# A change to a kernel

A Trainium2 kernel in raw Bass. Each change is traced through the code before it is run; then its result is given, and at the end why.

## The inputs

From the reference program:

~~~python
kernel_name = 'mk_hybrid_d1_jaxref_r8_2f8aec'
~~~

The reference program's inputs, by name, type and shape:

~~~text
L0_attn_a_x: float32 [16, 512, 128]
L0_attn_a_ln_gamma: float32 [128]
L0_attn_a_ln_beta: float32 [128]
L0_attn_a_W_qkv: float32 [128, 384]
L0_attn_a_b_qkv: float32 [384]
L0_attn_a_W_proj: float32 [128, 128]
L0_attn_a_b_proj: float32 [128]
L0_attn_b_Wq: float32 [128, 128]
L0_attn_b_Wk: float32 [128, 128]
L0_attn_b_Wv: float32 [128, 128]
L0_attn_b_Wo: float32 [128, 128]
L0_ffn_macro_w: float32 [128, 4]
L0_ffn_micro_w: float32 [4, 128, 2]
L0_ffn_gate_w: float32 [8, 128, 256]
L0_ffn_up_w: float32 [8, 128, 256]
L0_ffn_down_w: float32 [8, 256, 128]
~~~

## The kernel

This version passes the check below. Parts that the changes do not touch are left out, as marked.

~~~python
from contextlib import ExitStack
import concourse.bass as bass
from concourse import mybir
P = 128
NB, SEQ, D = 16, 512, 128
HEADS, HD = 16, 8
TPB = SEQ // P
NT = NB * TPB
HG = 4
NG = NB * HEADS // HG
VW = P // HG
EXPERTS, FF, RG = 8, 256, 4
# ... lines 13 to 19 left out
REPEATS = [3, 2, 1]
MROW = 64
# ... lines 22 to 31 left out
def wait(eng, sem, value):
    if not isinstance(value, int) or value > 0:
        eng.wait_ge(sem, value)
# ... lines 35 to 53 left out
class Phase:
# ... lines 55 to 61 left out
    def __exit__(self, *a):
        if self.blocks:
            self.blocks.pop().__exit__(*a)
            if self.used and a[0] is None:
                with self.nc.Block() as clear:
                    @clear.sync
                    def _(sp):
                        for sem in self.used:
                            sp.sem_clear(sem)
        return self.ctx.__exit__(*a)
    def sb(self, name, shape, dt):
        return self.ctx.enter_context(self.nc.sbuf_tensor(f"{self.name}_{name}", shape, dt))
    def ps(self, name, shape, dt=F32):
        return self.ctx.enter_context(self.nc.psum_tensor(f"{self.name}_{name}", shape, dt))
    def sem(self, name):
        self.used.append(self.ctx.enter_context(self.nc.semaphore(f"{self.name}_{name}")))
        return self.used[-1]
    def software_sems(self, n):
        return [self.own_sems.pop() for _ in range(n)]
    def sems(self, name, n):
        return [self.sem(f"{name}{i}") for i in range(n)]
    def block(self):
        self.blocks.append(self.nc.Block())
        return self.blocks[-1].__enter__()
def load_constants(nc, name, loads):
    with Phase(nc, name) as ph:
        landed = ph.sem("landed")
        block = ph.block()
        @block.sync
        def _(sp):
            for dst, src in loads:
                sp.dma_start(dst, src).then_inc(landed, 16)
            sp.wait_ge(landed, 16 * len(loads))
def finish_stats(nc, name, stats, mean, rstd, twice):
    with Phase(nc, name) as ph:
        tmp = ph.sb("tmp", [P, NT], F32)
        var = ph.sb("var", [P, NT], F32)
        inner = ph.sb("inner", [P, 2, NT], F32)
        dve_step, var_ready, std_ready = ph.sem("dve_step"), ph.sem("var_ready"), ph.sem("std_ready")
        block = ph.block()
        @block.vector
        def _(dve):
            dve.tensor_tensor(tmp[:], stats[:, :, 1], stats[:, :, 4], ALU.subtract)
            dve.tensor_tensor(var[:], stats[:, :, 2], stats[:, :, 5], ALU.add)
            dve.tensor_tensor(mean[:], stats[:, :, 1], stats[:, :, 4], ALU.add).then_inc(dve_step, 1)
            dve.wait_ge(dve_step, 1)
            dve.tensor_tensor(tmp[:], tmp[:], tmp[:], ALU.mult)
            dve.tensor_scalar(var[:], var[:], 1.0 / D, None, ALU.mult)
            dve.tensor_scalar(mean[:], mean[:], 0.5, None, ALU.mult).then_inc(dve_step, 1)
            dve.wait_ge(dve_step, 2)
            dve.scalar_tensor_tensor(inner[:, 0], tmp[:], 0.25, var[:], ALU.mult, ALU.add).then_inc(dve_step, 1)
            dve.wait_ge(dve_step, 3)
            dve.tensor_scalar(var[:], inner[:, 0], EPS_LN, None, ALU.add).then_inc(var_ready, 1)
            dve.wait_ge(std_ready, 1)
            dve.reciprocal(rstd[:], tmp[:]).then_inc(dve_step, 1)
            if twice:
                dve.wait_ge(dve_step, 4)
                dve.tensor_tensor(inner[:, 1], rstd[:], rstd[:], ALU.mult).then_inc(dve_step, 1)
                dve.wait_ge(dve_step, 5)
                dve.tensor_tensor(inner[:, 0], inner[:, 0], inner[:, 1], ALU.mult).then_inc(dve_step, 1)
                dve.wait_ge(dve_step, 6)
                dve.tensor_scalar(var[:], inner[:, 0], EPS_LN, None, ALU.add).then_inc(var_ready, 1)
                dve.wait_ge(std_ready, 2)
                dve.reciprocal(inner[:, 1], tmp[:]).then_inc(dve_step, 1)
                dve.wait_ge(dve_step, 7)
                dve.tensor_tensor(rstd[:], rstd[:], inner[:, 1], ALU.mult)
        @block.scalar
        def _(act):
            for n in range(2 if twice else 1):
                act.wait_ge(var_ready, n + 1)
                act.activation(tmp[:], var[:], ACT.Sqrt).then_inc(std_ready, 1)
def project(nc, name, src, mean, rstd, w, scratch, identity, special):
    q_parts, k_parts, v_strips = scratch
    with Phase(nc, name) as ph:
        xn = ph.sb("xn", [P, 2, TPB, D], F32)
        xT = ph.sb("xT", [P, 2, SEQ], F32)
        parts = ph.sb("parts", [P, 2, 2, 3, KEYS], BF16)
        x_special = ph.sb("x_special", [P, 2, P], F32)
        rest = ph.sb("rest", [P, 2, 2, SEQ], F32)
        VT = TPB + 1 if special else TPB
        KW = KEYS if special else SEQ
        strips = ph.sb("strips", [P, 2, VT, HEADS, VW], F32)
        scaled = ph.sb("scaled", [P, P + 1], F32)
        p_xT = ph.ps("p_xT", [P, 2, SEQ])
        p_qk = ph.ps("p_qk", [P, 2, 2, SEQ])
        p_v = ph.ps("p_v", [P, 2, SEQ])
        setup = ph.sem("setup")
        xn_ready, xT_done, xT_ready = (ph.sems(n, 2) for n in ("xn_ready", "xT_done", "xT_ready"))
        qk_ready, v_ready = ph.sems("qk_ready", 2), ph.sems("v_ready", 2)
        hi_ready, rest_ready = ph.sems("hi_ready", 2), ph.sems("rest_ready", 2)
# ... lines 152 to 157 stand in the diff
        def _(dve):
            dve.memset(strips[:], 1.0)
            if special:
                dve.memset(x_special[:], 0.0)
                for u in range(2):
                    dve.memset(parts[:, u, 1, :, SEQ:KEYS], 0.0)
            dve.tensor_scalar(scaled[:, 0:P], w["q"][:], SCALE, None, ALU.mult)
            dve.tensor_scalar(scaled[:, P:P + 1], w["bq"][:], SCALE, None, ALU.mult).then_inc(setup, 1)
            dve.wait_ge(setup, 1)
            def front(i, u):
                b = 2 * i + u
                wait(dve, xT_done[u], i)
                for t in range(TPB):
                    tile = TPB * b + t
                    last = dve.tensor_scalar(xn[:, u, t, :], src[:, tile, :], mean[:, bass.ds(tile, 1)],
                                             rstd[:, bass.ds(tile, 1)], ALU.subtract, ALU.mult)
                last.then_inc(xn_ready[u], 1)
            def back(i, u):
                wait(dve, stored[u], 16 * n_stores * i)
                for z in range(2):
                    bias = scaled[:, P:P + 1] if z == 0 else w["bk"][:]
                    dve.wait_ge(hi_ready[u], 2 * i + z + 1)
                    wait(dve, lo_ready[u], 2 * i)
                    dve.scalar_tensor_tensor(rest[:, u, z, :], p_qk[:, u, z, :], bias, parts[:, u, z, 0, 0:SEQ],
                                             ALU.add, ALU.subtract).then_inc(rest_ready[u], 1)
                    dve.wait_ge(rest_ready[u], 2 * i + z + 1)
                    dve.tensor_copy(parts[:, u, z, 1, 0:SEQ], rest[:, u, z, :]).then_inc(mid_ready[u], 1)
                dve.wait_ge(v_ready[u], i + 1)
                if special:
                    dve.tensor_tensor(strips[:, u, TPB, :, 0:HD],
                                      p_xT[:, u, 0:P].rearrange("p (h d) -> p h d", h=HEADS),
                                      w["bv"][:].rearrange("p (h d) -> p h d", h=HEADS), ALU.add)
                dve.tensor_tensor(strips[:, u, 0:TPB, :, 0:HD],
                                  p_v[:, u, :].rearrange("p (t h d) -> p t h d", t=TPB, h=HEADS),
                                  w["bv"][:].rearrange("p (o h d) -> p o h d", o=1, h=HEADS)
                                  .to_broadcast([P, TPB, HEADS, HD]), ALU.add).then_inc(v_copied[u], 1)
            one_ahead(dve, front, back, NB // 2)
        @block.scalar
        def _(act):
            act.wait_ge(setup, 1)
            def front(i, u):
                act.wait_ge(xT_done[u], i + 1)
                wait(act, v_ready[u], i)
                act.activation(xT[:, u, :], p_xT[:, u, :], ACT.Identity, scale=w["gamma"][:],
                               bias=w["beta"][:]).then_inc(xT_ready[u], 1)
            def back(i, u):
                wait(act, stored[u], 16 * n_stores * i)
                for z in range(2):
                    bias = scaled[:, P:P + 1] if z == 0 else w["bk"][:]
                    act.wait_ge(qk_ready[u], 2 * i + z + 1)
                    act.activation(parts[:, u, z, 0, 0:SEQ], p_qk[:, u, z, :], ACT.Identity,
                                   bias=bias).then_inc(hi_ready[u], 1)
            one_ahead(act, front, back, NB // 2)
        @block.gpsimd
        def _(pool):
            pool.wait_ge(setup, 1)
            def step(i, u):
# ... lines 215 to 220 stand in the diff
                        last = pool.tensor_copy(x_special[:, u, c:c + n], xT[:, u, first:end:stride])
                        c += n
                    last.then_inc(x_special_ready[u], 1)
                wait(pool, stored[u], 16 * n_stores * i)
                for z in range(2):
                    pool.wait_ge(mid_ready[u], 2 * i + z + 1)
                    pool.tensor_tensor(parts[:, u, z, 2, 0:SEQ], rest[:, u, z, :], parts[:, u, z, 1, 0:SEQ],
# ... lines 228 to 233 stand in the diff
                        last = pool.tensor_copy(parts[:, u, 1, :, c:c + n], parts[:, u, 1, :, first:end:stride])
                        c += n
                    last.then_inc(k_special_ready[u], 1)
            in_turns(pool, step, NB // 2, 2)
        @block.tensor
        def _(pe):
            pe.wait_ge(setup, 1)
            def front(i, u):
                pe.wait_ge(xn_ready[u], i + 1)
                wait(pe, xT_ready[u], i)
                if special:
                    wait(pe, v_copied[u], i)
                for t in range(TPB):
                    last = pe.transpose(p_xT[:, u, t * P:(t + 1) * P], xn[:, u, t, :], identity[:])
                last.then_inc(xT_done[u], 1)
            def back(i, u):
                pe.wait_ge(xT_ready[u], i + 1)
                wait(pe, rest_ready[u], 2 * i)
                pe.matmul(p_qk[:, u, 0, :], scaled[:, 0:P], xT[:, u, :], start=True, stop=True)\
                    .then_inc(qk_ready[u], 1)
                pe.matmul(p_qk[:, u, 1, :], w["k"][:], xT[:, u, :], start=True, stop=True)\
                    .then_inc(qk_ready[u], 1)
                wait(pe, v_copied[u], i)
                if special:
                    pe.wait_ge(x_special_ready[u], i + 1)
                    pe.matmul(p_xT[:, u, 0:P], x_special[:, u, :], w["v"][:], start=True, stop=True)
                for t in range(TPB):
                    last = pe.matmul(p_v[:, u, t * P:(t + 1) * P], xT[:, u, t * P:(t + 1) * P], w["v"][:],
                                     start=True, stop=True)
                last.then_inc(v_ready[u], 1)
            one_ahead(pe, front, back, NB // 2)
        @block.sync
        def _(sp):
            q_by_seq = q_parts.rearrange("s (b g) r t -> s b (g r) t", g=HG)
            k_by_seq = k_parts.rearrange("s (b g) r t -> s b (g r) t", g=HG)
            v_by_seq = v_strips.rearrange("(b g) p t c -> b g p t c", g=HG)
# ... lines 270 to 278 stand in the diff
                for g in range(HG):
                    sp.dma_start(v_by_seq[b, g],
                                 strips[:, u, :, g * HG:(g + 1) * HG, :].rearrange("p t j c -> p t (j c)"))\
                        .then_inc(stored[u], 16)
            in_turns(sp, step, NB // 2, 2)
            for u in range(2):
                sp.wait_ge(stored[u], 16 * n_stores * (NB // 2))
def attend(nc, name, scratch, ctx_out, identity, identity_bf, masks, penalties):
    q_parts, k_parts, v_strips = scratch
    causal = masks is not None
    KW, VT = (KEYS, TPB + 1) if causal else (SEQ, TPB)
    def fixed(v):
        return causal and v >= HG // 2
    def passes(v):
        if fixed(v):
            return [[(TPB, 0, SEQ)], [(t, t * P, (t + 1) * P) for t in range(TPB)]]
        return [[(t, t * P if causal else 0, SEQ)] for t in range(TPB)]
    PASSES = [len(passes(v)) for v in range(HG)]
    with Phase(nc, name) as ph:
        NBUF, NP = 4, 8
# ... lines 299 to 305 stand in the diff
        none = ph.sb("none", [P, HG * TPB], F32)
        max_rows = ph.sb("max_rows", [P, NBUF, P], BF16)
        probs = ph.sb("probs", [P, NP, SEQ], F32)
        ctx_sb = ph.sb("ctx_sb", [P, SEQ], F32)
        den = ph.sb("den", [P, 2, TPB, HG], F32)
        p_max = ph.ps("p_max", [P, 2, 2, SEQ])
        p_sc = ph.ps("p_sc", [P, 2, SEQ])
        p_ctx = ph.ps("p_ctx", [P, SEQ])
# ... lines 314 to 320 stand in the diff
        rows_ready, rows_copied = ph.sem("rows_ready"), ph.sem("rows_copied")
# ... lines 322 to 328 stand in the diff
            return 4 * k + c + m, (c + m) % NBUF, k + (c + m) // NBUF
        def passes_before(k, c, m=0):
            n, v, use = at(k, c, m)
            return sum(PASSES) * use + sum(PASSES[0:v])
        def pipeline(eng, step, first=-3, last=NG):
            for n in range(first, 5):
                step(n // 4, n % 4)
            with eng.Fori(1, NB - 1) as k:
                for c in range(1, 5):
                    step(k, c)
            for n in range(NG - 3, last + 1):
                step(n // 4, n % 4)
        def inside(k, c, m):
# ... lines 342 to 362 stand in the diff
                col = TPB * j + 2 * half
                dve.wait_ge(max_scores, MAXU * n + m + 1)
                if causal and not fixed(v):
                    for r in range(2):
                        last = dve.tensor_reduce(neg_max[:, v, col + r:col + r + 1],
                                                 p_max[:, m % 2, r, 0:P * (2 * half + r + 1)], AX.X, ALU.max,
                                                 negate=True)
                else:
                    width = P + NSP if causal else SEQ
                    last = dve.tensor_reduce(neg_max[:, v, col:col + 2], p_max[:, m % 2, :, 0:width],
                                             AX.X, ALU.max, negate=True)
                last.then_inc(max_done, 1)
            def normalise(k, c):
                n, v, use = at(k, c, -1)
                turned = p_tr[:].rearrange("p (t j w) -> p t j w", t=TPB, j=HG)
                dve.wait_ge(ctx_turned, n + 1)
                dve.tensor_scalar(den[:, 0], turned[:, :, :, HD], EPS_DEN, None, ALU.max).then_inc(norm_step, 1)
                dve.wait_ge(norm_step, 2 * n + 1)
                dve.reciprocal(den[:, 1], den[:, 0]).then_inc(norm_step, 1)
                dve.wait_ge(norm_step, 2 * n + 2)
                dst = ctx_out[:].rearrange("p (b t) c -> p b t c", t=TPB)[:, use, :, v * HG * HD:(v + 1) * HG * HD]
                dve.tensor_tensor(dst.rearrange("p t (j d) -> p t j d", j=HG), turned[:, :, :, 0:HD],
                                  den[:, 1].rearrange("p t (j o) -> p t j o", o=1)
                                  .to_broadcast([P, TPB, HG, HD]), ALU.mult).then_inc(normalised, 1)
            def step(k, c):
                for m in range(MAXU):
                    if inside(k, c, 2):
                        reduce_unit(k, c, m)
                    if m == 5 and inside(k, c, -1):
                        normalise(k, c)
# ... lines 393 to 400 stand in the diff
                part = [max_parts[:, v, s * HG * TPB:(s + 1) * HG * TPB] for s in range(3)]
                pool.wait_ge(max_done, MAXU * (n + 1))
                pool.tensor_tensor(part[0], neg_max[:, v, :], none[:], ALU.subtract).then_inc(split_step, 1)
                pool.wait_ge(split_step, 4 * n + 1)
                pool.tensor_tensor(max_rest[:, v, :], neg_max[:, v, :], part[0], ALU.subtract)\
                    .then_inc(split_step, 1)
                pool.wait_ge(split_step, 4 * n + 2)
                pool.tensor_tensor(part[1], max_rest[:, v, :], none[:], ALU.subtract).then_inc(split_step, 1)
# ... lines 409 to 428 stand in the diff
                wait(act, ctx_turned, n)
                act.copy(ctx_sb[:], p_ctx[:]).then_inc(ctx_copied, 1)
            def step(k, c):
                n, v, _ = at(k, c)
                before = passes_before(k, c)
                for s in range(HG * len(passes(v))):
                    if inside(k, c, 0):
                        first, end = passes(v)[s // HG][0][1], passes(v)[s // HG][-1][2]
                        act.wait_ge(scores, HG * before + s + 1)
                        if s % HG == 0:
                            wait(act, products, before + s // HG - 1)
                        act.activation(probs[:, s % NP, first:end], p_sc[:, s % 2, first:end], ACT.Exp)\
# ... lines 441 to 448 stand in the diff
        @block.tensor
        def _(pe):
            def max_unit(k, c, m):
                n, v, use = at(k, c, 2)
# ... lines 453 to 458 stand in the diff
                    bank, q = p_max[:, m % 2, r], qs[v][:, j, qt * P:(qt + 1) * P]
                    if not causal:
                        last = pe.matmul(bank[:, 0:SEQ], q, ks[v][:, j, :], start=True, stop=True)
                    elif fixed(v):
                        pe.matmul(bank[:, 0:P], q, ks[v][:, j, qt * P:(qt + 1) * P], start=True, stop=False)
                        pe.matmul(bank[:, 0:P], identity_bf[:], masks[:, 0, (2 + qt) * P:(3 + qt) * P],
                                  start=False, stop=True)
                        last = pe.matmul(bank[:, P:P + NSP], q, ks[v][:, j, SEQ:SEQ + NSP], start=True, stop=True)
                    else:
                        near = max(0, qt - 1) * P
                        pe.matmul(bank[:, 0:(qt + 1) * P], q, ks[v][:, j, 0:(qt + 1) * P], start=True, stop=False)
                        last = pe.matmul(bank[:, near:(qt + 1) * P], identity_bf[:],
                                         masks[:, 0, near - (qt - 1) * P:2 * P], start=False, stop=True)
                last.then_inc(max_scores, 1)
            def score_unit(k, c, s):
# ... lines 474 to 480 stand in the diff
                    last = pe.matmul(p_sc[:, s % 2, first:end], ks[v][:, j, kt * P:(kt + 1) * P],
                                     qs[v][:, j, first:end], start=True, stop=not masked)
                    if masked:
                        near = min(end, first + 2 * P)
                        mask = (2 + kt) * P if fixed(v) else 0
                        last = pe.matmul(p_sc[:, s % 2, first:near], identity_bf[:],
# ... lines 487 to 494 stand in the diff
                for kt, first, end in passes(v)[number]:
                    for j in range(HG):
                        last = pe.matmul(p_ctx[VW * j:VW * (j + 1), first:end], vs[v][:, kt, j, :],
                                         probs[:, (HG * number + j) % NP, first:end], start=(number == 0),
                                         stop=(number == len(passes(v)) - 1 and end == SEQ))
                last.then_inc(products, 1)
            def turn_rows(k, c):
                n, v, _ = at(k, c, 1)
                pe.wait_ge(split_step, 4 * (n + 1))
                wait(pe, normalised, n - 2)
                pe.transpose(p_tr_bf[:, 0:P], max_parts[:, v, :], identity_bf[:]).then_inc(rows_ready, 1)
            def turn_ctx(k, c):
                n, _, _ = at(k, c, -1)
                pe.wait_ge(ctx_copied, n + 1)
                wait(pe, normalised, n)
                if inside(k, c, 1):
                    pe.wait_ge(rows_copied, n + 3)
# ... lines 512 to 518 stand in the diff
                    if inside(k, c, 0):
                        score_unit(k, c, s)
                    if s == 4 and inside(k, c, 1):
                        turn_rows(k, c)
                    if s % per_max == per_max - 1 and inside(k, c, 2):
                        max_unit(k, c, s // per_max)
                    if s == 1 and inside(k, c, -1):
                        value_products(k, c, len(passes((c - 1) % 4)) - 1, -1)
                    if s in (6, 10, 14) and inside(k, c, 0):
                        value_products(k, c, (s - 6) // 4)
                    if s == min(8, HG * number - 2) and inside(k, c, -1):
                        turn_ctx(k, c)
# ... lines 531 to 540 stand in the diff
                    sp.dma_start(qs[v][rows, :, :].rearrange("p j t -> p (j t)"),
                                 q_parts[part:part + 1, n].rearrange("s (d j) t -> s d (j t)", d=HD)
                                 .to_broadcast([times, HD, HG * SEQ])).then_inc(loaded[v], 16)
                    sp.dma_start(ks[v][rows, :, :].rearrange("p j t -> p (j t)"),
# ... lines 545 to 557 stand in the diff
        cx = ph.sb("cx", [P, 2, TPB, D], F32)
        cT = ph.sb("cT", [P, 2, SEQ], F32)
        y = ph.sb("y", [P, 2, TPB, D], F32)
        st = ph.sb("st", [P, 2, TPB, 6], F32)
        p_cT = ph.ps("p_cT", [P, 2, SEQ])
        p_y = ph.ps("p_y", [P, 2, TPB, D])
        copied, turned, cT_ready, y_ready, biased, added, kept, counted = (
            ph.sems(n, 2) for n in ("copied", "turned", "cT_ready", "y_ready", "biased", "added", "kept", "counted"))
        x_by_seq = x[:].rearrange("p (b t) d -> p b t d", t=TPB)
        ctx_by_seq = ctx_in[:].rearrange("p (b t) d -> p b t d", t=TPB)
        block = ph.block()
        @block.tensor
        def _(pe):
            def front(i, u):
                pe.wait_ge(copied[u], i + 1)
                wait(pe, cT_ready[u], i)
                for t in range(TPB):
                    last = pe.transpose(p_cT[:, u, t * P:(t + 1) * P], cx[:, u, t, :], identity[:])
                last.then_inc(turned[u], 1)
            def back(i, u):
                pe.wait_ge(cT_ready[u], i + 1)
                wait(pe, biased[u], i)
                for t in range(TPB):
                    last = pe.matmul(p_y[:, u, t, :], cT[:, u, t * P:(t + 1) * P], w["o"][:], start=True, stop=True)
                last.then_inc(y_ready[u], 1)
            one_ahead(pe, front, back, NB // 2)
        @block.scalar
        def _(act):
            def front(i, u):
                act.wait_ge(turned[u], i + 1)
                wait(act, y_ready[u], i)
                act.copy(cT[:, u, :], p_cT[:, u, :]).then_inc(cT_ready[u], 1)
            def back(i, u):
                act.wait_ge(added[u], i + 1)
                act.copy(x_by_seq[:, 2 * i + u], y[:, u]).then_inc(kept[u], 1)
            one_ahead(act, front, back, NB // 2)
        @block.vector
        def _(dve):
            def front(i, u):
                wait(dve, turned[u], i)
                dve.tensor_copy(cx[:, u], ctx_by_seq[:, 2 * i + u]).then_inc(copied[u], 1)
            def back(i, u):
                b = 2 * i + u
                dve.wait_ge(y_ready[u], i + 1)
                wait(dve, kept[u], i)
                dve.tensor_tensor(y[:, u], p_y[:, u],
                                  w["bo"][:].rearrange("p (o d) -> p o d", o=1).to_broadcast([P, TPB, D]),
                                  ALU.add).then_inc(biased[u], 1)
                dve.wait_ge(biased[u], i + 1)
                dve.tensor_tensor(y[:, u], x_by_seq[:, b], y[:, u], ALU.add).then_inc(added[u], 1)
                dve.wait_ge(added[u], i + 1)
                wait(dve, counted[u], 2 * i)
                for t in range(TPB):
                    last = dve.bn_stats(st[:, u, t, :], y[:, u, t, :])
                last.then_inc(counted[u], 1)
                dve.wait_ge(counted[u], 2 * i + 1)
                dve.tensor_copy(stats[:].rearrange("p (b t) s -> p b t s", t=TPB)[:, b], st[:, u])\
                   .then_inc(counted[u], 1)
            one_ahead(dve, front, back, NB // 2)
def route(nc, name, x, mean, rstd, w, identity, positions, weights, slot_group):
    NS = RG + EXPERTS
    with Phase(nc, name) as ph:
        xn = ph.sb("xn", [P, 2, TPB, D], F32)
        xT = ph.sb("xT", [P, 2, SEQ], F32)
        logits = ph.sb("logits", [P, NT, NS], F32)
        sig = ph.sb("sig", [P, NT, NS], F32)
        top = ph.sb("top", [P, NT], F32)
        top_w = ph.sb("top_w", [P, 2, NT], F32)
        taken = ph.sb("taken", [P, NT], F32)
        equal = ph.sb("equal", [P, NT, RG], F32)
        onehot = ph.sb("onehot", [P, NT, RG], F32)
        onehot_bf = ph.sb("onehot_bf", [P, NT, RG], BF16)
        chosen = ph.sb("chosen", [P, NT, RG, EPG], F32)
        micro = ph.sb("micro", [P, NT, EPG], F32)
        micro_sum = ph.sb("micro_sum", [P, NT], F32)
        counts = ph.sb("counts", [P, 3, NT, RG], F32)
        padded = ph.sb("padded", [P, RG], I32)
        starts = ph.sb("starts", [P, 2, RG], F32)
# ... lines 636 to 641 left out
        xn_ready, turned, xT_ready, log_ready, log_copied = (
            ph.sems(n, 2) for n in ("xn_ready", "turned", "xT_ready", "log_ready", "log_copied"))
        sig_ready, onehot_ready, rank_ready, dve_step = (
            ph.sem(n) for n in ("sig_ready", "onehot_ready", "rank_ready", "dve_step"))
# ... lines 646 to 749 left out
def scatter_rows(nc, name, x, mean, rstd, positions, weights, sorted_rows, clear):
    with Phase(nc, name) as ph:
        NR = 4
# ... lines 753 to 755 left out
        zeroed, cleared, begun = ph.sem("zeroed"), ph.sem("cleared"), ph.sem("begun")
        ready, written = ph.sems("ready", NR), ph.software_sems(NR)
        block = ph.block()
        if clear:
            @block.sync
            def _(sp):
                sp.wait_ge(zeroed, 1)
                flat = sorted_rows.rearrange("(q p s) c -> q p (s c)", q=4, p=P)
                for q in range(4):
                    sp.dma_start(flat[q], zero[:]).then_inc(cleared, 16)
# ... lines 766 to 778 left out
        def _(pool):
            if clear:
                pool.wait_ge(cleared, 16 * 4)
            def step(i, u):
                pool.wait_ge(ready[u], i + 1)
                pool.sem_inc(begun, 1)
# ... lines 785 to 789 left out
def experts(nc, name, sorted_rows, sorted_out, slot_group, w, identity):
    with Phase(nc, name) as ph:
        NR = 4
# ... lines 793 to 802 left out
        loaded, stored = ph.sems("loaded", NR), ph.software_sems(2)
        x_turned, xT_ready, gu_ready, silu_ready = (ph.sem(n) for n in ("x_turned", "xT_ready", "gu_ready", "silu_ready"))
        hidden_ready, h_turned, hT_ready, y_ready, y_copied = (
            ph.sem(n) for n in ("hidden_ready", "h_turned", "hT_ready", "y_ready", "y_copied"))
# ... lines 807 to 809 left out
        def pipeline(eng, body):
            body(0)
            with eng.Fori(1, SLOTS // NR - 1) as i:
                body(i)
            body(SLOTS // NR - 1)
        def steps(step):
            def body(i):
                for u in range(NR + 1 if isinstance(i, int) and i == SLOTS // NR - 1 else NR):
                    step(i, u)
            return body
        def first(s):
            return isinstance(s, int) and s == 0
        def last_slot(s):
            return isinstance(s, int) and s == SLOTS - 1
        def past(s):
            return isinstance(s, int) and s == SLOTS
        @block.sync
        def _(sp):
            def step(i, u):
# ... lines 829 to 831 left out
                wait(sp, hidden_ready, s - NR + 1)
                wait(sp, x_turned, s - NR + 1)
                sp.dma_start(rows[:, u, :], rows_by_slot[s]).then_inc(loaded[u], 16)
            pipeline(sp, steps(step))
        @block.scalar
        def _(act):
            def step(i, u):
                s = NR * i + u
                if not first(s):
# ... lines 841 to 847 left out
            pipeline(act, steps(step))
        @block.vector
        def _(dve):
# ... lines 851 to 854 left out
            def step(i, u):
                s = NR * i + u
                if first(s):
# ... lines 858 to 860 left out
                if not past(s):
                    dve.wait_ge(silu_ready, s + 1)
                    wait(dve, h_turned, s - 1)
                    for e in range(EPG):
                        last = dve.scalar_tensor_tensor(hidden[:, u % 2, e, :], act_g[:, u % 2, e, :],
# ... lines 866 to 868 left out
                if not first(s):
# ... lines 870 to 873 left out
            pipeline(dve, steps(step))
        @block.gpsimd
        def _(pool):
            def step(i, u):
                s = NR * i + u
                if not first(s):
                    pool.wait_ge(y_copied, s)
                    pool.dma_start(out_by_slot[s - 1], y[:, (u - 1) % 2, :]).then_inc(stored[(u - 1) % 2], 16)
            pipeline(pool, steps(step))
# ... lines 883 to 885 left out
        def _(pe):
            gu = w["gate_up"][:].rearrange("p (g e) f -> p g e f", g=RG)
            dn = w["down"][:].rearrange("p (g c) d -> p g c d", g=RG)
            def turn_x(s, v, i):
                pe.wait_ge(loaded[v], 16 * (i + 1))
# ... lines 891 to 896 left out
            def body(i):
                ends = isinstance(i, int) and i == SLOTS // NR - 1
                group = {u: pe.value_load(slot_group[0:1, bass.ds(NR * i + u, 1)], min_val=0, max_val=RG - 1)
                         for u in range(0 if first(i) else -1, NR)}
                for u in range(NR + 1 if ends else NR):
                    s = NR * i + u
                    if first(s):
# ... lines 904 to 908 left out
                    if not first(s):
# ... lines 910 to 920 left out
                    if not first(s):
# ... lines 922 to 927 left out
            pipeline(pe, body)
def gather_rows(nc, name, x, positions, sorted_out, stats):
    with Phase(nc, name) as ph:
        NR = 4
# ... lines 932 to 934 left out
        indexed, fetched, added = ph.sems("indexed", NR), ph.software_sems(NR), ph.sems("added", NR)
        counted, kept = ph.sems("counted", NR), ph.sems("kept", NR)
        begun = ph.sem("begun")
# ... lines 938 to 957 left out
        def _(pool):
            def step(i, u):
                pool.wait_ge(indexed[u], i + 1)
                wait(pool, kept[u], i)
                pool.sem_inc(begun, 1)
# ... lines 963 to 974 left out
def build(nc, a, out):
    with Phase(nc, "all") as ph:
        Phase.own_sems = [ph.sem(f"software_dma{i}") for i in range(2 * (4 + 2 + 4))]
# ... lines 978 to 980 left out
        before = ph.sb("before_f", [P, P], F32)
# ... lines 982 to 990 left out
        q_parts = nc.dram_tensor("q_parts", [3, NG, HG * HD, SEQ], BF16, kind="Internal").ap()
        sorted_rows = nc.dram_tensor("sorted_rows", [SLOTS * P, ROW], F32, kind="Internal").ap()
        sorted_out = nc.dram_tensor("sorted_out", [SLOTS * P, D], F32, kind="Internal").ap()
        scratch = [(q_parts, nc.dram_tensor(f"k_parts{z}", [3, NG, HG * HD, SEQ + z * P], BF16, kind="Internal").ap(),
                    nc.dram_tensor(f"v_strips{z}", [NG, P, TPB + z, HG * VW], F32, kind="Internal").ap())
# ... lines 996 to 1017 left out
        with Phase(nc, "load") as ld:
            x_landed, weights_landed = ld.sems("x_landed", 4), ld.sem("weights_landed")
            block = ld.block()
            @block.sync
            def _(sp):
                for q, (dst, src) in enumerate(loads[0:4]):
                    sp.dma_start(dst, src).then_inc(x_landed[q], 16)
                for dst, src in loads[4:]:
                    sp.dma_start(dst, src).then_inc(weights_landed, 16)
                sp.wait_ge(weights_landed, 16 * len(loads[4:]))
# ... lines 1028 to 1038 left out
                dve.tensor_copy(ffn["before"][:], before[:])
# ... lines 1040 to 1059 left out
        with Phase(nc, "m") as mk:
            masks = mk.sb("masks", [P, 2, (2 + TPB) * P], BF16)
            penalties = mk.sb("penalties", [P, 2, SEQ + KEYS], BF16)
            with Phase(nc, "mf") as mf:
                masks_f = mf.sb("masks_f", [P, 2, (2 + TPB) * P], F32)
                penalties_f = mf.sb("penalties_f", [P, 2, SEQ + KEYS], F32)
                masks_landed, penalties_landed = mf.sem("masks_landed"), mf.sem("penalties_landed")
                block = mf.block()
                @block.sync
                def _(sp):
                    sp.dma_start(masks_f[:], a["masks"]).then_inc(masks_landed, 16)
                    sp.dma_start(penalties_f[:], a["penalties"]).then_inc(penalties_landed, 16)
# ... lines 1072 to 1079 left out
        with Phase(nc, "out") as o:
            stored = o.sem("stored")
            block = o.block()
            @block.sync
            def _(sp):
                out_v = out.rearrange("b (t p) d -> p (b t) d", p=P)
                for q in range(4):
                    sp.dma_start(out_v[:, NT // 4 * q:NT // 4 * (q + 1), :], x[:, NT // 4 * q:NT // 4 * (q + 1), :]).then_inc(stored, 16)
                sp.wait_ge(stored, 16 * 4)
def shape_constants():
# ... lines 1090 to 1093 left out
    seen = [causal & ((i - j < STRIDE) | (j % STRIDE == i % STRIDE)),
            causal & ((j // STRIDE == i // STRIDE) | (j % STRIDE >= STRIDE - 1))]
    strided, fixed = (np.where(ok, 0.0, never).astype(np.float32) for ok in seen)
    masks = np.zeros((P, 2, (2 + TPB) * P), np.float32)
# ... lines 1098 to 1103 left out
    penalties = np.zeros((P, 2, SEQ + KEYS), np.float32)
    penalties[MROW:MROW + 3, :, SEQ:] = 1.0
    token = np.arange(SEQ)
    row = MROW + 3
# ... lines 1108 to 1113 left out
    row = MROW + 3
# ... lines 1115 to 1156 left out
~~~

## The check

Each version is built for the chip and then run in the instruction-level simulator with its race detector on. The run must end, and the outputs must be finite and agree with the reference within bounds. A version can fail by a data race, a semaphore race, a deadlock, NaN or inf, wrong values, a read of memory that it has not written, or a refusal by the build. The simulator fills memory that was never written with NaN and refuses most reads of bytes that still belong to an earlier tile.

## Change 1, to the kernel above

~~~diff
--- before.py
+++ after.py
@@ -152,6 +152,7 @@
         mid_ready, lo_ready, v_copied = ph.sems("mid_ready", 2), ph.sems("lo_ready", 2), ph.sems("v_copied", 2)
         x_special_ready, k_special_ready = ph.sems("x_special_ready", 2), ph.sems("k_special_ready", 2)
         stored = ph.sems("stored", 2)
+        waited = ph.sem("waited")
         n_stores = 6 + HG
         block = ph.block()
         @block.vector
@@ -215,6 +216,7 @@
                 if special:
                     pool.wait_ge(xT_ready[u], i + 1)
                     wait(pool, v_ready[u], i)
+                    pool.sem_inc(waited, 1)
                     c = 0
                     for first, end, stride in SPECIAL:
                         n = len(range(first, end, stride))
@@ -228,6 +230,7 @@
                                        ALU.subtract).then_inc(lo_ready[u], 1)
                 if special:
                     pool.wait_ge(lo_ready[u], 2 * i + 2)
+                    pool.sem_inc(waited, 1)
                     c = SEQ
                     for first, end, stride in SPECIAL:
                         n = len(range(first, end, stride))
@@ -270,9 +273,10 @@
             def step(i, u):
                 b = 2 * i + u
                 for z, dst, width in ((0, q_by_seq, SEQ), (1, k_by_seq, KW)):
-                    sp.wait_ge(lo_ready[u], 2 * i + z + 1)
                     if z == 1 and special:
                         sp.wait_ge(k_special_ready[u], i + 1)
+                    else:
+                        sp.wait_ge(lo_ready[u], 2 * i + z + 1)
                     for s in range(3):
                         sp.dma_start(dst[s, b], parts[:, u, z, s, 0:width]).then_inc(stored[u], 16)
                 sp.wait_ge(v_copied[u], i + 1)
@@ -299,7 +303,6 @@
         qs = [ph.sb(f"qs{v}", [P, HG, SEQ], BF16) for v in range(NBUF)]
         ks = [ph.sb(f"ks{v}", [P, HG, KW], BF16) for v in range(NBUF)]
         vs = [ph.sb(f"vs{v}", [P, VT, HG, VW], F32) for v in range(NBUF)]
-        zeros = ph.sb("zeros", [3, HG * SEQ], BF16)
         neg_max = ph.sb("neg_max", [P, NBUF, HG * TPB], F32)
         max_rest = ph.sb("max_rest", [P, NBUF, HG * TPB], F32)
         max_parts = ph.sb("max_parts", [P, NBUF, P], BF16)
@@ -314,7 +317,8 @@
         p_tr = ph.ps("p_tr", [P, SEQ])
         p_tr_bf = p_tr[:].bitcast(BF16)
         setup = ph.sem("setup")
-        loaded = ph.sems("loaded", NBUF)
+        loaded, v_loaded = ph.sems("loaded", NBUF), ph.sems("v_loaded", NBUF)
+        rows_cleared = ph.sem("rows_cleared")
         max_landed = ph.sems("max_landed", NBUF)
         max_scores, max_done = ph.sem("max_scores"), ph.sem("max_done")
         split_step, split_done = ph.sem("split_step"), ph.sem("split_done")
@@ -322,7 +326,7 @@
         scores, exps, products = ph.sem("scores"), ph.sem("exps"), ph.sem("products")
         ctx_copied, ctx_turned, normalised = ph.sem("ctx_copied"), ph.sem("ctx_turned"), ph.sem("normalised")
         norm_step = ph.sem("norm_step")
-        LOADS = 2 * len(REPEATS) + 2
+        LOADS = 2 * len(REPEATS)
         MAXU = 2 * HG
         block = ph.block()
         def at(k, c, m=0):
@@ -342,21 +346,19 @@
             return not isinstance(k, int) or 0 <= 4 * k + c + m < NG
         @block.vector
         def _(dve):
+            dve.memset(max_parts[:], 0.0)
+            dve.memset(none[:], 0.0)
             for v in range(NBUF):
                 dve.memset(qs[v][:], 0.0)
-                dve.memset(ks[v][:], 0.0)
-            dve.memset(zeros[:], 0.0)
-            dve.memset(max_parts[:], 0.0)
-            dve.memset(none[:], 0.0).then_inc(setup, 1)
-            dve.wait_ge(setup, 1)
-            for v in range(NBUF):
+                dve.memset(ks[v][:], 0.0).then_inc(setup, 1)
+                dve.wait_ge(setup, 2 * v + 1)
                 if causal:
                     for j in range(HG):
                         dve.tensor_copy(qs[v][MROW:P, j, :], penalties[MROW:P, v // 2, 0:SEQ])
                         last = dve.tensor_copy(ks[v][MROW:P, j, :], penalties[MROW:P, v // 2, SEQ:])
                 else:
                     last = dve.memset(ks[v][MROW:MROW + 3, :, :], 1.0)
-            last.then_inc(setup, 1)
+                last.then_inc(setup, 1)
             def reduce_unit(k, c, m):
                 n, v, _ = at(k, c, 2)
                 j, half = m // 2, m % 2
@@ -393,8 +395,15 @@
             pipeline(dve, step, first=-2)
         @block.gpsimd
         def _(pool):
-            pool.wait_ge(setup, 1)
             def step(k, c):
+                if inside(k, c, 3):
+                    n, v, _ = at(k, c, 3)
+                    if isinstance(k, int) and n < NBUF:
+                        pool.wait_ge(setup, 2 * v + 2)
+                    wait(pool, split_step, 4 * (n - 1))
+                    wait(pool, scores, HG * passes_before(k, c))
+                    pool.memset(qs[v][MROW:MROW + 3, :, :], 0.0).then_inc(rows_cleared, 1)
+                    pool.wait_ge(rows_cleared, n + 1)
                 if not inside(k, c, 2):
                     return
                 n, v, _ = at(k, c, 2)
@@ -409,20 +418,13 @@
                 pool.wait_ge(split_step, 4 * n + 3)
                 pool.tensor_tensor(part[2], max_rest[:, v, :], part[1], ALU.subtract)\
                     .then_inc(split_step, 1)
-            pipeline(pool, step, first=-2)
+            pipeline(pool, step, first=-3)
         @block.scalar
         def _(act):
             def copy_rows(k, c):
                 n, v, _ = at(k, c, 1)
                 act.wait_ge(rows_ready, n + 1)
                 act.copy(max_rows[:, v, :], p_tr_bf[:, 0:P]).then_inc(rows_copied, 1)
-            def move_rows(k, c):
-                n, v, _ = at(k, c, 1)
-                act.wait_ge(rows_copied, n + 1)
-                for part in range(3):
-                    act.dma_start(qs[v][MROW + part:MROW + part + 1, :, :].rearrange("p j (t c) -> p (j t) c", c=P),
-                                 max_rows[part * HG * TPB:(part + 1) * HG * TPB, v, :])\
-                        .then_inc(max_landed[v], 16)
             def copy_ctx(k, c):
                 n, _, _ = at(k, c, -1)
                 act.wait_ge(products, passes_before(k, c))
@@ -441,8 +443,6 @@
                             .then_inc(exps, 1)
                     if s == 5 and inside(k, c, 1):
                         copy_rows(k, c)
-                    if s == 6 and inside(k, c, 1):
-                        move_rows(k, c)
                     if s == 4 and inside(k, c, -1):
                         copy_ctx(k, c)
             pipeline(act, step, first=-1)
@@ -453,6 +453,7 @@
                 j, half = m // 2, m % 2
                 if m == 0:
                     pe.wait_ge(loaded[v], 16 * LOADS * (use + 1))
+                    pe.wait_ge(rows_cleared, n + 1)
                 wait(pe, max_done, MAXU * n + m - 1)
                 for r in range(2):
                     qt = 2 * half + r
@@ -474,7 +475,7 @@
                 n, v, use = at(k, c)
                 j = s % HG
                 if s == 0:
-                    pe.wait_ge(max_landed[v], 16 * 3 * (use + 1))
+                    pe.wait_ge(max_landed[v], 16 * (use + 1))
                 wait(pe, exps, HG * passes_before(k, c) + s - 1)
                 for kt, first, end in passes(v)[s // HG]:
                     masked = causal and kt < TPB
@@ -487,8 +488,10 @@
                                          masks[:, 1, mask:mask + near - first], start=False, stop=True)
                 last.then_inc(scores, 1)
             def value_products(k, c, number, m=0):
-                n, v, _ = at(k, c, m)
+                n, v, use = at(k, c, m)
                 before = passes_before(k, c, m)
+                if number == 0:
+                    pe.wait_ge(v_loaded[v], 16 * (use + 1))
                 pe.wait_ge(exps, HG * (before + number + 1))
                 if number == 0:
                     wait(pe, ctx_copied, n)
@@ -512,7 +515,6 @@
                 for t in range(TPB):
                     last = pe.transpose(p_tr[:, t * P:(t + 1) * P], ctx_sb[:, t * P:(t + 1) * P], identity[:])
                 last.then_inc(ctx_turned, 1)
-            pe.wait_ge(setup, 2)
             def step(k, c):
                 number, per_max = len(passes(c % 4)), HG * len(passes(c % 4)) // MAXU
                 for s in range(HG * number):
@@ -531,10 +533,16 @@
             pipeline(pe, step, first=-2)
         @block.sync
         def _(sp):
+            def move_rows(k, c):
+                n, v, _ = at(k, c, 1)
+                sp.wait_ge(rows_copied, n + 1)
+                sp.dma_start(qs[v][MROW:MROW + 3, :, :].rearrange("p j t -> p (j t)"),
+                             max_rows[0:3 * HG * TPB, v, :]).then_inc(max_landed[v], 16)
             def load(k, c):
                 n, v, _ = at(k, c, 3)
-                if inside(k, c, -1):
-                    wait(sp, products, passes_before(k, c))
+                if isinstance(k, int) and n < NBUF:
+                    sp.wait_ge(setup, 2 * v + 2)
+                wait(sp, scores, HG * passes_before(k, c))
                 r = 0
                 for part, times in enumerate(REPEATS):
                     rows = slice(HD * r, HD * (r + times))
@@ -545,13 +553,17 @@
                                  k_parts[0:times, n].rearrange("s (d j) t -> s d (j t)", d=HD))\
                         .then_inc(loaded[v], 16)
                     r += times
-                sp.dma_start(qs[v][MROW:MROW + 3, :, :].rearrange("p j t -> p (j t)"), zeros[:])\
-                    .then_inc(loaded[v], 16)
-                sp.dma_start(vs[v][:].rearrange("p t j c -> p t (j c)"), v_strips[n]).then_inc(loaded[v], 16)
-            sp.wait_ge(setup, 2)
+            def load_values(k, c):
+                n, v, _ = at(k, c, 3)
+                wait(sp, products, passes_before(k, c))
+                sp.dma_start(vs[v][:].rearrange("p t j c -> p t (j c)"), v_strips[n]).then_inc(v_loaded[v], 16)
             def step(k, c):
                 if inside(k, c, 3):
                     load(k, c)
+                if inside(k, c, 1):
+                    move_rows(k, c)
+                if inside(k, c, 3):
+                    load_values(k, c)
             pipeline(sp, step, first=-3)
 def attention_out(nc, name, x, ctx_in, w, identity, stats):
     with Phase(nc, name) as ph:
~~~

### Trace

1. The diff, in order.
 - `project`: new semaphore `waited`; two `pool.sem_inc(waited, 1)` under `if special`; the sync engine waits only for `k_special_ready[u]` before the z=1 stores when special.
 - `attend` allocation: `zeros` is removed; `v_loaded` (4) and `rows_cleared` (1) are new; `LOADS` goes from 8 to 6.
 - Vector setup: `setup` now steps twice per buffer, ending at 8.
 - Pool: a memset of `qs[v][64:67]` per unit, and the pipeline starts at -3.
 - Scalar: `move_rows` is removed.
 - PE: new waits on `rows_cleared`, `max_landed` (16 per use) and `v_loaded`; the `setup` wait is removed.
 - Sync: one `move_rows` DMA, loads wait on `scores`, and `load_values` is split off to wait on `products`.

2. `project`, stores at z=1. Could `parts[:, u, 1, 2]` be stored before it is written? Pool runs `pool.wait_ge(lo_ready[u], 2 * i + 2)` and only then issues the copies whose last increments `k_special_ready[u]`. The hi part precedes `rest_ready`, `mid_ready` and so `lo_ready`. The non-special case still waits `2 * i + z + 1`. Ordered.

3. `waited` has no waiter and reaches 2*16=32. It is incremented by Pool alone and cleared by the clearing block after the main block exits. `pool.sem_inc` is already used with `begun`. It cannot satisfy a foreign wait.

4. Vector setup. For v=0: memsets of `qs[0]` and `ks[0]`, `setup`=1, wait 1, fills, `setup`=2. For v=3: 7, wait 7, then 8. The constant `last.then_inc` now sits inside the loop, in both branches. `max_parts` and `none` are written before the first increment; the Trainium skill states that VectorE's queue is strict FIFO. The rewrite of rows 64 up over the memset is held by `dve.wait_ge(setup, 2 * v + 1)`.

5. Pool, first trips. Index -3 is step(-1, 1): `at(k, c, 3)` gives n=0, v=0, use=0. It waits `setup` 2; `split_step` target is -4 and `scores` target is negative (when causal, 4*(-12+4) = -32), both skipped. The memset makes `rows_cleared`=1, then it returns because -3+2 is outside. Index -2: n=1, `setup` 4, then the split of unit 0. Index -1: n=2, `setup` 6, `split_step`>=4, which the split of unit 0 gives. Index 0: n=3, `setup` 8. Indices 1 to 4 give n=4 to 7, whose slots were prepared already. `none` and `max_parts` are covered by the first `setup` wait.

6. Pool, middle trip, index i=8: n=11, v=3. Does the memset meet readers of unit 7? `scores` must reach HG times the passes of units 0 to 7, so all score matmuls of unit 7 are complete, and max matmuls of unit 7 precede them on PE, where the Trainium skill says matmuls complete in program order. The row DMA of unit 7 is ordered too, since PE waited on `max_landed` before those scores. `split_step` target 40 is met by units 0 to 9, the last being split at index 7. The memset is on partitions 64 to 66, in SBUF, all of one Q7 core; the loads touch rows 0 to 47. No overlap.

7. Readers of the cleared rows. `max_unit` at m==0 waits `rows_cleared` n+1. Units are cleared in order by one engine, so n+1 identifies the right clear. `ks[v]` constants reach PE through setup, the sync engine's `sp.wait_ge(setup, 2 * v + 2)`, the loads and `loaded[v]`. The removed PE `setup` wait is thereby replaced; `max_parts` reaches it through Pool and `split_step`.

8. Load counts. Three parts, one q and one k DMA each: 6, equal to `2 * len(REPEATS)`. `vs` has one DMA, awaited as 16*(use+1). The wait sits at `number == 0`; PE calls it with number 0 at s==6 in both 8-step and 16-step units, before the later passes. The late call at s==1 has number 1 or 3, behind the same wait.

9. Reuse of loaded buffers. `qs` and `ks` are read only by max and score matmuls, so the `scores` wait covers unit n-4. `vs` is read only by products; `wait(sp, products, passes_before(k, c))` at index n-3 covers units through n-4. Each semaphore therefore has only one use's DMAs outstanding, avoiding the shared-count hazard the Trainium skill describes under DMA.

10. The row DMA. Destination `[3, 2048]` bf16 is 6144 elements; source `max_rows[0:48, v, :]` is 48*128=6144. Destination element (part, j*512+t*128+c) meets source row part*16+j*4+t, column c, the same mapping as the three old DMAs. Is an unequal shape legal? The q load already pairs a 24 by 2048 destination with a 3 by 8 by 2048 source, so equal shapes are not demanded there; here, however, the split falls inside the row. Each side's own pattern steps partitions only in its leading dim, so the skill's rule on partition steps is met as written. A residual risk stays with the builder's handling of the pair.

11. Ordering of the row DMA. It waits `rows_copied` n+1, whose chain goes back through `rows_ready`, `split_step`, `max_done` and `max_scores` to the max matmuls of that unit, the last readers of zero rows, and through `rows_cleared` to the memset. Scores then wait `max_landed[v]` 16*(use+1). Rewriting `max_rows[:, v]` four units later comes through a PE `turn_rows` issued after PE's wait for the old landing. Closed by that wait.

12. Deadlock. Could the sync queue block on `move_rows` while holding what produces it? At sync index i-1: load(i+2) needs scores through i-2; move_rows(i) needs `turn_rows(i)` at PE index i-1, s==4, which needs split(i) from Pool index i-2. Before that point PE needs loaded(i+1) and rows_cleared(i+1), both from index i-2, and values(i-1), issued at i-4. The scalar copy at s==5 needs only scores of unit i-1. load_values(i+2) needs products through i-2, issued by PE at index i-1, s==1. PE index i, s==0 then has its landing. Pool at i-1 needs scores through i-2, and its split(i+1) follows PE's max units. No cycle.

13. Prologue and tail. Sync index -1: load(2), move_rows(0), values(2). PE index -1 turns rows of unit 0 at s==4 after max units 0 to 3 of unit 1, whose load was issued at sync index -2. Index 60 loads unit 63; index 62 moves rows of unit 63; later calls are gated by `inside`. The Pool tail has no memset past n=63. Every new DMA increment is awaited by PE, so the final clear is safe.

14. Space. `zeros` frees 4096 bytes per partition and five semaphores are added here, one in `project`. No PSUM change.

15. Weighing. No unordered access, count mismatch or cycle was found. The riskiest new access is the Pool memset of `qs[v][MROW:MROW + 3]`, closed before by `wait(pool, scores, HG * passes_before(k, c))` and after by `pe.wait_ge(rows_cleared, n + 1)`. The remaining doubt is the build's acceptance of the `[3, 2048]` from `[48, 128]` DMA. The forecast is a pass.

Verdict before the run: it passes the check (chance of passing: 84 in 100).

### Result

The version passed the check.

## Why change 1 passed

A near version failed with a data race:

~~~text
RaceCondition: Serialization hazard (Pool instruction with Q7 core 0 writing SBUF partitions 64-79 then Pool instruction with Q7 core 4 writing SBUF partitions 64-79): the earlier instruction is Pool instruction #39 and engine Pool is only synchronized with Pool instructions through #38 when the current instruction issues; two Q7 cores both reading, or both writing, the same 16 SBUF partitions at the same time can corrupt data and hang the Pool engine (seen on trn2 hardware). Make the Pool engine wait for the earlier instruction's completion before it issues the current one.
Earlier instruction:
[cut]
~~~

From that version to this one (the hunks that bear on the fault; 9 others are left out):

~~~diff
--- before.py
+++ after.py
@@ -393,9 +396,13 @@
         @block.gpsimd
         def _(pool):
-            pool.wait_ge(setup, 1)
             def step(k, c):
                 if inside(k, c, 3):
+                    n, v, _ = at(k, c, 3)
+                    if isinstance(k, int) and n < NBUF:
+                        pool.wait_ge(setup, 2 * v + 2)
+                    wait(pool, split_step, 4 * (n - 1))
                     wait(pool, scores, HG * passes_before(k, c))
-                    pool.memset(qs[at(k, c, 3)[1]][MROW:MROW + 3, :, :], 0.0).then_inc(rows_cleared, 1)
+                    pool.memset(qs[v][MROW:MROW + 3, :, :], 0.0).then_inc(rows_cleared, 1)
+                    pool.wait_ge(rows_cleared, n + 1)
                 if not inside(k, c, 2):
                     return
~~~

The easiest break is on the Pool queue. The memset of `qs[v][MROW:MROW + 3, :, :]` starts at partition 64. Counting cores from the operand's start, core 0 writes partitions 64-66. The split's `tensor_tensor` calls start at 0, so core 4 writes 64-79. The rule, from the message: two Q7 cores must not write the same 16 partitions unless Pool waits for the earlier instruction's completion. The Trainium skill's GPSIMD page agrees that consecutive Pool instructions are no barrier between cores.

After the memset, `pool.wait_ge(rows_cleared, n + 1)` holds the split back. Before it, `wait(pool, split_step, 4 * (n - 1))` awaits unit n-2's split, the last one issued.

Inside `step`, the near version had only the `scores` wait before the memset and no wait for the memset's completion after it. Its message names core 0 writing, then core 4, synchronized only through #38. The pair is likely the memset of unit 1 and the first split write of unit 0: `max_done` there reaches back only through `rows_cleared` 1. The reverse order, split then memset, was equally unguarded; no printed message shows it. The kernel before change 1 had no Pool memset in `attend`; a DMA from `zeros` cleared the rows. The purpose of the `waited` increments is not shown by any run.

On a chip. No chip run of this version is shown, and a pass in the simulator leaves that open.

The trace in hindsight. No step decided it. Step 6 came nearest, "all of one Q7 core", with the right target 40, but never compared that core with the split's core 4. Step 15 is false: "closed before by `wait(pool, scores, ...)` and after by `pe.wait_ge(rows_cleared, n + 1)`" orders the PE readers and, through them, the row DMA, but not the neighbouring splits on Pool; Pool's own `split_step` and `rows_cleared` waits close the riskiest pair. Step 12 is false in "needs only scores of unit i-1": `copy_rows` also waits on `rows_ready`, and `products` waits precede it. It is also false that PE needs values(i-1) before that point: the `v_loaded` wait for unit i-1 comes at s==6, after `turn_rows` at s==4. No cycle follows from either. Step 13's "after max units 0 to 3" holds only when causal; otherwise `per_max` is 2 and only units 0 and 1 precede. The pass settles step 10's doubt: the build takes the `[3, 2048]` from `[48, 128]` DMA.

To carry over. When a Pool instruction with a non-zero start partition is added among full-height Pool instructions, count Q7 cores from each operand's start and check for a completion wait on Pool both before and after it.
